# A change to a kernel

A Trainium2 kernel in raw Bass. Each change is traced through the code before it is run; then its result is given, and at the end why.

## The inputs

From the reference program:

~~~python
kernel_name = 'mk_macaron_d1_jaxref_r8_d6fcc6'
~~~

The reference program's inputs, by name, type and shape:

~~~text
L0_attn_x: float32 [32, 256, 128]
L0_attn_Wq: float32 [128, 128]
L0_attn_bq: float32 [128]
L0_attn_Wk: float32 [128, 128]
L0_attn_bk: float32 [128]
L0_attn_Wv: float32 [128, 128]
L0_attn_bv: float32 [128]
L0_attn_Wo: float32 [128, 128]
L0_attn_bo: float32 [128]
L0_attn_phase_modulators: float32 [16, 16]
L0_attn_interference_weights: float32 [16]
L0_ffn_cn_w1: float32 [128, 128]
L0_ffn_cn_b1: float32 [128]
L0_ffn_cn_w2: float32 [128, 64]
L0_ffn_cn_b2: float32 [64]
L0_ffn_cn_w3: float32 [64, 32]
L0_ffn_cn_b3: float32 [32]
L0_ffn_cn_w4: float32 [32, 1]
L0_ffn_cn_b4: float32 [1]
L0_ffn_gc_w1: float32 [128, 64]
L0_ffn_gc_b1: float32 [64]
L0_ffn_gc_w2: float32 [64, 32]
L0_ffn_gc_b2: float32 [32]
L0_ffn_gc_w3: float32 [32, 1]
L0_ffn_gc_b3: float32 [1]
L0_ffn_adaptive_range: float32 [1]
~~~

## The kernel

This version passes the check below. Parts that the changes do not touch are left out, as marked.

~~~python
from contextlib import ExitStack
import numpy as np
import concourse.bass as bass
from concourse import mybir
ALU = mybir.AluOpType
ACT = mybir.ActivationFunctionType
AX = mybir.AxisListType
F32 = mybir.dt.float32
I32 = mybir.dt.int32
U32 = mybir.dt.uint32
P = 128
BATCH, SEQ = 32, 256
TOKENS = BATCH * SEQ
TILES = TOKENS // P
HEADS, HD, WL = 16, 8, 16
GROUPS, HPG = 4, 4
STRIP = 32
QUADS, BPQ = BATCH // 4, 4
QTOK = BPQ * SEQ
BANK = 512
# ... lines 21 to 26 left out
_WIDTHS = [
# ... lines 28 to 31 left out
    ("bo", P), ("wo", GROUPS * P),
# ... lines 33 to 40 left out
COL, PARAM_COLS = _columns(_WIDTHS)
# ... lines 42 to 45 left out
def col(params, name, k=0, n=None):
    a, w = COL[name] if name in COL else EARLY[name]
    return params[:, a + k:a + k + (w if n is None else n)]
class Store:
    pass
class Load:
    def __init__(self, nc, ctx, s, x_in, params_in, early_in):
        def sem(name):
            return ctx.enter_context(nc.semaphore(name))
        params_loaded, early_loaded = sem("params_loaded"), sem("early_loaded")
        ones_set, squares_ready, sums_ready = sem("ones_set"), sem("squares_ready"), sem("sums_ready")
        angle_ready, sine_ready, step = sem("angle_ready"), sem("sine_ready"), sem("load_step")
        early = ctx.enter_context(nc.sbuf_tensor("early", [P, EARLY_COLS], F32))
        scratch = ctx.enter_context(nc.sbuf_tensor("guard_scratch", [P, 5 * P], F32))
        angle = ctx.enter_context(nc.sbuf_tensor("guard_angle", [P, 3, HEADS * WL], F32))
        turns = ctx.enter_context(nc.sbuf_tensor("guard_turns", [P, HEADS * WL], I32))
        tops = ctx.enter_context(nc.sbuf_tensor("guard_tops", [P, 4], F32))
        psum = ctx.enter_context(nc.psum_tensor("guard_psum", [P, BANK], F32))
# ... lines 64 to 71 left out
        def vector(dve):
# ... lines 73 to 75 left out
            for k, name in enumerate(("wq", "wk", "bq", "bk")):
# ... lines 77 to 80 left out
            nc.vector.tensor_scalar(angle[:, 0, :], pm, 1.0 / np.pi, 0.5, ALU.mult, ALU.add).then_inc(step, 1)
# ... lines 82 to 87 left out
            nc.vector.scalar_tensor_tensor(out=angle[:, 0, :], in0=angle[:, 1, :], scalar=-hi, in1=pm,
                                           op0=ALU.mult, op1=ALU.add).then_inc(step, 1)
            dve.wait_ge(step, 4)
            nc.vector.scalar_tensor_tensor(out=angle[:, 2, :], in0=angle[:, 1, :], scalar=-(np.pi - hi),
                                           in1=angle[:, 0, :], op0=ALU.mult, op1=ALU.add).then_inc(step, 1)
            dve.wait_ge(step, 5)
            nc.vector.tensor_scalar(angle[:, 0, :], angle[:, 2, :], np.pi / 2, None, ALU.add).then_inc(angle_ready, 1)
# ... lines 95 to 100 left out
            for k in range(2):
                nc.vector.scalar_tensor_tensor(out=scratch[:, (k + 3) * P:(k + 4) * P],
                                               in0=scratch[:, (k + 3) * P:(k + 4) * P], scalar=2.0,
                                               in1=scratch[:, (k + 1) * P:(k + 2) * P],
                                               op0=ALU.mult, op1=ALU.add).then_inc(step, 1)
            dve.wait_ge(step, 9)
            nc.vector.tensor_reduce(tops[:, 0:2], scratch[:, 3 * P:5 * P].rearrange("p (a b) -> p a b", a=2),
                                    AX.X, ALU.max).then_inc(step, 1)
# ... lines 109 to 122 left out
            pe.wait_ge(ones_set, 2)
            pe.wait_ge(squares_ready, 1)
            nc.tensor.matmul(psum[:, 0:2 * P], scratch[:, 0:P], scratch[:, P:3 * P], start=True,
                             stop=True).then_inc(sums_ready, 1)
        def scalar(act):
            act.wait_ge(angle_ready, 1)
            nc.scalar.activation(angle[:, 1, :], angle[:, 0, :], ACT.Sin).then_inc(sine_ready, 1)
            act.wait_ge(sine_ready, 1)
        def vector_late(dve):
            dve.wait_ge(params_loaded, 16)
            ar = col(s.params, "arange")
            nc.vector.tensor_scalar(s.ffn_consts[:, 0:1], ar, 0.3, None, ALU.mult).then_inc(step, 1)
            nc.vector.tensor_scalar(s.ffn_consts[:, 1:2], ar, 0.7, None, ALU.mult).then_inc(step, 1)
            nc.vector.tensor_scalar(s.ffn_consts[:, 2:3], col(s.params, "b4"), 0.5, None, ALU.mult).then_inc(step, 1)
            nc.vector.tensor_scalar(s.ffn_consts[:, 3:4], col(s.params, "gb3"), 0.5, None, ALU.mult).then_inc(step, 1)
            dve.wait_ge(step, 18)
        self.params_loaded = params_loaded
        self.sync, self.vector, self.tensor, self.scalar, self.vector_late = sync, vector, tensor, scalar, vector_late
ST = 16
STEPS = CYCLES * TILES // ST
NORM_GROUPS = TILES // 8
class Norm:
    def __init__(self, nc, ctx, s, tag, psum, bank, keep=None, tiles_of=None):
        def sem(name):
            return ctx.enter_context(nc.semaphore(f"{name}_{tag}"))
        def sb(name, shape):
            return ctx.enter_context(nc.sbuf_tensor(f"{name}_{tag}", shape, F32))
        self.nc, self.s = nc, s
# ... lines 151 to 157 stand in the diff
        self.held = NORM_GROUPS if keep is not None else 2
        self.normed = keep if keep is not None else sb("ln_normed", [P, 16, P])
        tiles = (5, 2, 1) if keep is not None else (5, 3, 0)
        self.tiles = [tiles] * NORM_GROUPS if tiles_of is None else tiles_of
        self.psum, self.bank = psum, bank
    def moments_of(self, dve, g):
        nc = self.nc
        if g:
            dve.wait_ge(self.moments_ready, 8 * g)
        for k in range(8):
            nc.vector.bn_stats(self.stats[:, k, :], self.s.x[:, 8 * g + k, :]).then_inc(self.stats_ready, 1)
        for k in range(8):
            dve.wait_ge(self.stats_ready, 8 * g + k + 1)
            nc.vector.bn_aggr(self.moments[:, 8 * g + k, :], self.stats[:, k, :]).then_inc(self.moments_ready, 1)
    def tiles_for(self, g, engine):
        first = sum(self.tiles[g][:engine])
        return range(first, first + self.tiles[g][engine])
    def root(self, act, g, n=1):
        t = slice(8 * g, 8 * (g + n))
        act.wait_ge(self.moments_ready, 8 * (g + n))
        self.nc.scalar.activation(self.std[:, t], self.moments[:, t, 1], ACT.Sqrt,
                                  bias=self.s.eps[:]).then_inc(self.std_ready, n)
    def scalars(self, dve, g, n=1):
        t = slice(8 * g, 8 * (g + n))
        dve.wait_ge(self.std_ready, g + n)
        self.nc.vector.reciprocal(self.rstd[:, t], self.std[:, t]).then_inc(self.rstd_ready, n)
        dve.wait_ge(self.rstd_ready, g + n)
        self.nc.vector.scalar_tensor_tensor(out=self.shift[:, t], in0=self.moments[:, t, 0], scalar=-1.0,
                                            in1=self.rstd[:, t], op0=ALU.mult, op1=ALU.mult
                                            ).then_inc(self.scalars_ready, n)
        for k in range(g, g + n):
            self.normalise_dve(dve, k)
    def normalise_dve(self, dve, g):
        if self.tiles[g][2]:
            self.await_scalars(dve, g)
            for k in self.tiles_for(g, 2):
                ins = self.nc.vector.tensor_scalar(*self.tile(g, k), ALU.mult, ALU.add)
            ins.then_inc(self.dve_normed, 1)
    def await_scalars(self, eng, g):
        eng.wait_ge(self.scalars_ready, g + 1)
        if g >= self.held:
            eng.wait_ge(self.turned_ready, g - 1)
    def tile(self, g, k):
        t = 8 * g + k
        return (self.normed[:, 8 * (g % self.held) + k, :], self.s.x[:, t, :], self.rstd[:, t:t + 1],
                self.shift[:, t:t + 1])
    def normalise_pool(self, pool, g):
        self.await_scalars(pool, g)
        for k in self.tiles_for(g, 0):
            ins = self.nc.gpsimd.tensor_scalar(*self.tile(g, k), ALU.mult, ALU.add)
        ins.then_inc(self.pool_normed, 1)
    def normalise_act(self, act, g):
        self.await_scalars(act, g)
        for k in self.tiles_for(g, 1):
            dst, rows, rstd, shift = self.tile(g, k)
            ins = self.nc.scalar.activation(dst, rows, ACT.Identity, bias=shift, scale=rstd)
        ins.then_inc(self.act_normed, 1)
    def turn(self, pe, g):
        pe.wait_ge(self.pool_normed, g + 1)
        pe.wait_ge(self.act_normed, g + 1)
        if self.tiles[g][2]:
            pe.wait_ge(self.dve_normed, sum(1 for n in self.tiles[:g + 1] if n[2]))
        if g >= 2:
            pe.wait_ge(self.ft_ready, g - 1)
        for k in range(8):
            b = self.bank + 2 * (g % 2) + k // 4
# ... lines 224 to 229 stand in the diff
        n = 2 * BANK
        if sums is None:
            ins = self.nc.scalar.copy(self.s.ft[:, g * n:(g + 1) * n], self.psum[:, b:b + 2, :].rearrange("p a q -> p (a q)"))
        else:
            for k in range(4):
                q = slice((k % 2) * SEQ, (k % 2 + 1) * SEQ)
                ins = self.nc.scalar.activation(self.s.ft[:, g * n + k * SEQ:g * n + (k + 1) * SEQ],
                                                self.psum[:, b + k // 2, q], ACT.Identity,
                                                accum_out=sums[:, 4 * g + k:4 * g + k + 1])
        ins.then_inc(self.ft_ready, 1)
def norm_phase(nc, s, tag, normed, inputs=None):
    with ExitStack() as ctx:
        psum = ctx.enter_context(nc.psum_tensor(f"ln_psum_{tag}", [P, 4, BANK], F32))
        norm = Norm(nc, ctx, s, tag, psum, 0, normed)
        load = Load(nc, ctx, s, *inputs) if inputs else None
        block = ctx.enter_context(nc.Block())
        def vector(dve):
            for g in range(NORM_GROUPS + 1):
                if g < NORM_GROUPS:
                    if load:
                        dve.wait_ge(s.x_loaded[g * s.x_chunks // NORM_GROUPS], 16)
                    norm.moments_of(dve, g)
                if g:
                    norm.scalars(dve, g - 1)
        def scalar(act):
            for g in range(NORM_GROUPS + 2):
                if g < NORM_GROUPS:
                    norm.root(act, g)
                if 1 <= g <= NORM_GROUPS:
                    norm.normalise_act(act, g - 1)
                if g >= 2:
                    norm.put(act, g - 2, s.row_sums)
            act.wait_ge(norm.ft_ready, NORM_GROUPS)
        def gpsimd(pool):
            for g in range(NORM_GROUPS):
                norm.normalise_pool(pool, g)
        def tensor(pe):
            for g in range(NORM_GROUPS):
                norm.turn(pe, g)
# ... lines 269 to 307 left out
def ffn_phase(nc, s, tag, normed, out):
    with ExitStack() as ctx:
        def sem(name):
            return ctx.enter_context(nc.semaphore(f"{name}_{tag}"))
        def sb(name, shape):
            return ctx.enter_context(nc.sbuf_tensor(f"{name}_{tag}", shape, F32))
        g_mm, g_act, base_ready = sem("g_mm"), sem("g_act"), sem("base_ready")
        l1_ready, h1_ready, l2_ready, h2_ready = sem("l1_ready"), sem("h1_ready"), sem("l2_ready"), sem("h2_ready")
        l3_ready, h3_ready, l4_ready, tanh_ready = sem("l3_ready"), sem("h3_ready"), sem("l4_ready"), sem("tanh_ready")
        coef_ready, prod_ready, rows_ready, rows_kept = (sem("coef_ready"), sem("prod_ready"), sem("rows_ready"),
                                                         sem("rows_kept"))
        turned_ready, ft_ready, half_added, x_ready, stored = (sem("turned_ready"), sem("ft_ready"), sem("half_added"),
                                                               sem("x_ready"), sem("stored"))
        g1, g2, gt, base = (sb("gc_h1", [P, BATCH]), sb("gc_h2", [P, BATCH]), sb("gc_tanh", [P, BATCH]),
                            sb("gc_base", [P, BATCH]))
        h1, h3 = sb("h1", [P, 4, BANK]), sb("h3", [P, BANK])
        h2 = sb("h2", [P, 4, BANK])
# ... lines 325 to 327 left out
        psum = ctx.enter_context(nc.psum_tensor(f"ffn_psum_{tag}", [P, 8, BANK], F32))
        L1, L2, L3, L4, TURN = 0, 2, 4, 5, 6
        norm = Norm(nc, ctx, s, tag + "_next", psum, 2) if out is None else None
        block = ctx.enter_context(nc.Block())
# ... lines 332 to 336 left out
        def chunk_cols(t, c, n=1):
            return bass.ds((t % 4) * (4 * BANK) + c * BANK, n * BANK)
        def iterations(eng, body, context_layer=None):
            for t in range(4):
                body(t, 0, t, False, t % 2)
                if context_layer is not None and t < 3:
# ... lines 343 to 351 left out
        def _(pe):
            def context_layer(k):
                if k:
                    pe.wait_ge(g_act, k)
                w, rows, hidden = (("gw1", P, s.row_sums), ("gw2", 64, g1), ("gw3", STRIP, g2))[k]
                nc.tensor.matmul(psum[0:(64, STRIP, P)[k], TURN + k % 2, 0:BATCH], col(p, w)[0:rows, :],
                                 hidden[0:rows, :], start=True, stop=True).then_inc(g_mm, 1)
            def turn(t, half, odd):
                if half == 0:
                    pe.wait_ge(rows_ready, t - 3)
                if not isinstance(t, int) or t > 4 or half:
                    pe.wait_ge(ft_ready, (t - 4) * 2 + half)
# ... lines 364 to 366 left out
                ins.then_inc(turned_ready, 1)
            def body(t, lo, hi, turns, odd):
# ... lines 369 to 378 left out
                if turns:
                    turn(t, 0, odd)
# ... lines 381 to 388 left out
                if turns:
                    turn(t, 1, odd)
# ... lines 391 to 402 left out
            def layer1(t, half, turns):
                if turns:
                    pe.wait_ge(ft_ready, (t - 4) * 2 + half + 1)
                for c in (2 * half, 2 * half + 1):
                    ins = nc.tensor.matmul(psum[:, L1 + c % 2, :], col(p, "w1"), s.ft[:, chunk_cols(t, c)],
# ... lines 408 to 410 left out
            if norm:
                for g in range(NORM_GROUPS):
                    norm.turn(pe, g)
        @block.scalar
        def _(act):
# ... lines 416 to 423 left out
            def put(t, half):
                act.wait_ge(turned_ready, (t - 4) * 2 + half + 1)
                nc.scalar.copy(s.ft[:, chunk_cols(t, 2 * half, 2)],
                               psum[:, TURN:TURN + 2, :].rearrange("p a q -> p (a q)")).then_inc(ft_ready, 1)
            def body(t, lo, hi, turns, odd):
# ... lines 429 to 435 left out
                if turns:
                    put(t, 0)
# ... lines 438 to 441 left out
                if turns:
                    put(t, 1)
# ... lines 444 to 455 left out
            if norm:
                for g in range(NORM_GROUPS + 2):
                    if g < NORM_GROUPS:
                        norm.root(act, g)
                    if 1 <= g <= NORM_GROUPS:
                        norm.normalise_act(act, g - 1)
                    if g >= 2:
                        norm.put(act, g - 2)
                act.wait_ge(norm.ft_ready, NORM_GROUPS)
        @block.gpsimd
        def _(pool):
# ... lines 467 to 470 left out
            if norm:
                for g in range(NORM_GROUPS):
                    norm.normalise_pool(pool, g)
        @block.vector
        def _(dve):
            dve.wait_ge(g_act, 3)
            nc.vector.tensor_scalar(base[:], gt[:], s.ffn_consts[:, 1:2], 0.1, ALU.mult, ALU.add).then_inc(base_ready, 1)
            dve.wait_ge(base_ready, 1)
            def product(u, first):
# ... lines 480 to 483 left out
                nc.vector.scalar_tensor_tensor(out=coef[:].rearrange("p (b o) -> p b o", o=2),
# ... lines 485 to 487 left out
                                               op0=ALU.mult, op1=ALU.add).then_inc(coef_ready, 1)
# ... lines 489 to 493 left out
            TWIST = ((0, 2, ALU.add), (1, 3, ALU.subtract), (2, 0, ALU.subtract), (3, 1, ALU.add))
            def cycle(u, first):
                product(u, first)
                if not (isinstance(u, int) and u < 2):
                    dve.wait_ge(rows_kept, u - 1)
                    dve.wait_ge(turned_ready, (u - 1) * 2)
# ... lines 500 to 508 left out
            with dve.Fori(STEPS - 8, STEPS - 4) as u:
# ... lines 510 to 512 left out
                nc.vector.scalar_tensor_tensor(out=xs, in0=fresh[:, fresh_tiles(u), :], scalar=0.5, in1=xs,
                                               op0=ALU.mult, op1=ALU.add).then_inc(half_added, 1)
            def last_cycle(u, k):
# ... lines 516 to 519 left out
                for dst, src, op in TWIST:
                    part = xs[:, :, dst * STRIP:(dst + 1) * STRIP]
                    ins = nc.vector.scalar_tensor_tensor(out=part, in0=prod[:, :, src * STRIP:(src + 1) * STRIP],
                                                         scalar=(0.5 if op == ALU.add else -0.5), in1=part,
                                                         op0=ALU.mult, op1=ALU.add)
                ins.then_inc(x_ready, 1)
            for k in range(4):
                last_cycle(STEPS - 4 + k, k)
                if norm:
                    dve.wait_ge(x_ready, k + 1)
                    for g in (2 * k, 2 * k + 1):
                        norm.moments_of(dve, g)
                    if k:
                        for g in (2 * k - 2, 2 * k - 1):
                            norm.scalars(dve, g)
            if norm:
                for g in (NORM_GROUPS - 2, NORM_GROUPS - 1):
                    norm.scalars(dve, g)
        @block.sync
        def _(sp):
            if out is None:
# ... lines 541 to 547 left out
BODIES = QUADS * GROUPS
PAIRS, HPP = 2, 2
# ... lines 550 to 573 left out
def slot_of(turn, phase):
    return (phase * len(TURNS) + turn) % 4
def slots_of(c, phase):
    return [slot_of(n, phase) for n, at in enumerate(TURNS) if at == c]
AT = (("st1", (1, 1, 2, 3)), ("k", (4,)), ("q", (5,)), ("turn", (7,)), ("v", (8,)), ("wo", (9,)),
      ("nat", (10, 11, 12, 12, 16, 17, 20, 20)), ("peak", (22,)), ("st0", (24, 24, 28, 28)))
AT_FIRST = (("natx", (0, 0, 1, 1)), ("peakx", (2, 2)), ("st1", (3, 3, 4, 4)), ("k", (5,)), ("q", (6,)), ("v", (8,))) + AT[6:]
def plan_of(first, last):
    plan = [[] for _ in range(CELLS)]
    for kind, cells in AT_FIRST if first else AT:
        for n, c in enumerate(cells):
# ... lines 585 to 594 left out
            elif kind in ("turn", "wo") and not first:
# ... lines 596 to 611 left out
def attention_phase(nc, s):
    with ExitStack() as ctx:
        def sem(name):
            return ctx.enter_context(nc.semaphore(name))
        def sb(name, shape, dt=F32):
            return ctx.enter_context(nc.sbuf_tensor(name, shape, dt))
        staged, work_ready, work_used = sem("staged"), sem("work_ready"), sem("work_used")
        exp_done, vec_exp_done, cell_done = sem("exp_done"), sem("vec_exp_done"), sem("cell_done")
        pass_done, pv_used, v_ready = sem("pass_done"), sem("pv_used"), sem("v_ready")
        zeros_set, sums_ready, fold_step, folded = sem("zeros_set"), sem("z_ready"), sem("fold_step"), sem("folded")
        wo_staged, part_ready = sem("wo_staged"), sem("part_ready")
        rows = sb("rows", [P, QTOK])
        gp = sb("gp", [P, GCOLS])
        wo_now = sb("wo_now", [STRIP + 1, P])
        km = sb("km", [P, BPQ, SEQ])
        qs = sb("qs", [P, BPQ, SEQ])
        v_next = sb("v_next", [P, BPQ, 2, HPG, STRIP])
        v_now = sb("v_now", [P, BPQ, 2, HPG, STRIP])
        peak = sb("peak", [P, BPQ, 2, P])
        st = s.big[:].rearrange("p (h j b x) f -> p h j b (x f)", h=PAIRS, j=HPP, b=BPQ)
        v_const = sb("v_const", [P, BPQ, 2, PAIRS, STRIP])
        ex = sb("ex", [P, VEC_SLOT + 1, BPQ, 2, SEQ])
        bits = sb("bits", [P, BPQ * BANK], U32)
        frac = sb("frac", [P, BPQ * BANK], U32)
        turned = sb("turned", [P, WL // 2, 8, STRIP])
        sums = sb("sums", [P, WL // 2, 8, HPP])
        gain = sb("gain", [P, WL // 2, 8, HPP])
        part = sb("part", [P, 8, HPP, HD])
        att = sb("att", [P, 8, STRIP])
        att_t = sb("att_t", [STRIP + 1, BPQ, SEQ])
# ... lines 642 to 648 stand in the diff
            for n in range(BODIES):
                body(n, n == 0, n == BODIES - 1, n % GROUPS)
        def taken(eng):
            return eng.If(eng.value_load(s.cos_is_one[0:1, 0:1], min_val=0, max_val=1) == 1)
        def zero(x):
            return isinstance(x, int) and x <= 0
        @block.gpsimd
        def _(pool):
            with taken(pool):
                nc.gpsimd.memset(peak[:], 0.0).then_inc(zeros_set, 1)
                nc.gpsimd.memset(v_next[:], 0.0).then_inc(zeros_set, 1)
                pool.wait_ge(zeros_set, 2)
                nc.gpsimd.memset(att_t[STRIP:STRIP + 1], 1.0 / GROUPS).then_inc(zeros_set, 1)
                pool.wait_ge(zeros_set, 3)
                for j in range(HPG):
                    at = (j % HPP) * V1 + HD
                    nc.gpsimd.memset(v_next[:, :, :, j, at:at + 1], 1.0).then_inc(zeros_set, 1)
                for g in range(NORM_GROUPS):
                    norm.normalise_pool(pool, g)
        @block.sync
        def _(sp):
            with taken(sp):
                def stage(i, used):
                    if used is not None:
                        sp.wait_ge(work_used, used)
                    sp.dma_start(gp[:], s.groups_in[:, bass.ds((i % GROUPS) * GCOLS, GCOLS)]).then_inc(staged, 16)
                    sp.dma_start(rows[:], s.ft[:, bass.ds((i // GROUPS) * QTOK, QTOK)]).then_inc(staged, 16)
                stage(0, None)
                stage(1, PROLOGUE.index(("v", 0)) + 1)
                stage(2, bursts_before(0) + place("v", 0, True, False) + 1)
                with sp.Fori(1, BODIES - 2) as i:
                    stage(i + 2, bursts_before(i) + (place("v", 0, False, False) + 1))
        @block.scalar
        def _(act):
            with taken(act):
                scale = act.alloc_register("channel_scale")
                nc.scalar.activation(table_call[:], s.eps[:], ACT.Exp)
                def body(i, first, last, phase):
                    for turn, c in enumerate(TURNS):
                        pair, within = c // PAIR_CELLS, c % PAIR_CELLS
                        slot = slot_of(turn, phase)
                        k = sorted(slots_of(c, phase)).index(slot)
                        w = 2 * (within // HPP) + k
                        act.reg_load(scale, s.chan_scale[0:1, bass.ds(
                            phase * (HPG * WL) + (pair * HPP + c % HPP) * WL + w, 1)].bitcast(I32))
                        if turn == 0:
                            act.wait_ge(work_used, PROLOGUE.index(("st", (0, BPQ - 1))) + 1 if first else bursts_before(i))
                        elif within == 0 and TURNS[turn - 1] != c:
                            act.wait_ge(work_used, bursts_before(i) + (place("st", (1, BPQ - 1), first, last) + 1))
                        read = TURNS[turn - 4]
                        if turn >= 4:
                            act.wait_ge(cell_done, i * CELLS + (read + 1))
                        elif not first:
                            act.wait_ge(cell_done, (i - 1) * CELLS + (read + 1))
                        nc.scalar.activation(ex[:, slot].rearrange("p b k q -> p (b k q)"),
                                             st[:, pair, c % HPP].rearrange("p b q -> p (b q)"), ACT.Exp,
                                             scale=scale).then_inc(exp_done, 1)
                body_loop(body)
                act.wait_ge(exp_done, BODIES * ACT_BODY)
# ... lines 708 to 718 stand in the diff
            with taken(pe):
                def burst(kind, k, n, slot, i, first, last):
                    if not isinstance(n, int) or n >= 2:
                        pe.wait_ge(work_used, n - 1)
                    n0 = bursts_before(i) if not zero(i + 1) else 0
                    def at(kind, k):
                        return PROLOGUE.index((kind, k)) if zero(i + 1) else place(kind, k, first, last)
                    if kind in ("k", "q"):
                        if kind == "k":
                            pe.wait_ge(staged, (i + 1) * 32 + 32)
                        w = gp[:, GK:GK + P] if kind == "k" else gp[:, GQ:GQ + P]
                        for t in range(2):
                            ins = nc.tensor.matmul(psum[:, slot + t, :], w, rows[:, t * BANK:(t + 1) * BANK],
                                                   start=True, stop=True)
                    elif kind == "v":
                        for t in range(8):
                            ins = nc.tensor.matmul(psum[:, slot, t * STRIP:(t + 1) * STRIP],
                                                   rows[:, t * P:(t + 1) * P], gp[:, GV:GV + STRIP],
                                                   start=(t == 0), stop=(t == 7), skip_group_check=True)
                    elif kind in ("nat", "natx"):
                        h, b = k
                        if k == (0, 0):
                            pe.wait_ge(work_used, n0 + (at("q", 0) + 1))
                        for qc in range(2):
                            for jj in range(HPP):
                                strip = slice((h * HPP + jj) * STRIP, (h * HPP + jj + 1) * STRIP)
                                ins = nc.tensor.matmul(psum[:, slot + jj, qc * SEQ:(qc + 1) * SEQ],
# ... lines 746 to 768 left out
                    elif kind == "turn":
# ... lines 770 to 773 left out
                    elif kind == "wo":
                        pe.wait_ge(work_used, n if last else n0 + (at("turn", 0) + 1))
# ... lines 776 to 781 left out
                def pv(i, c, phase):
# ... lines 783 to 794 left out
                    bank = PV + (c // HPP) % 4
                    for kc in range(2):
                        for b in range(BPQ):
                            ins = nc.tensor.matmul(psum[STRIP * b:STRIP * (b + 1), bank, :],
# ... lines 799 to 801 left out
                    if c in OFFLOADED:
                        power = (bits, frac)[order % 2][:].bitcast(F32).rearrange("p (b k q) -> p b k q", b=BPQ, k=2)
                        for kc in range(2):
                            for b in range(BPQ):
                                ins = nc.tensor.matmul(psum[STRIP * b:STRIP * (b + 1), bank, SEQ:2 * SEQ],
# ... lines 807 to 809 left out
                for n, (kind, k) in enumerate(PROLOGUE):
                    burst(kind, k, n, 2 * (n % 2), -1, False, False)
                def body(i, first, last, phase):
                    n0, u = bursts_before(i), 0
                    for c, bursts in enumerate(plan_of(first, last)):
                        for kind, k in bursts:
                            burst(kind, k, n0 + u, 2 * (u % 2), i, first, last)
# ... lines 817 to 819 left out
                n0 = bursts_before(BODIES - 1) + 6
                pe.wait_ge(pv_used, BODIES * WL)
                norm.turn(pe, 0)
                burst("turn", 0, n0, 0, BODIES, False, True)
                norm.turn(pe, 1)
                burst("wo", 0, n0 + 1, 2, BODIES, False, True)
                for g in range(2, NORM_GROUPS):
                    norm.turn(pe, g)
        @block.vector
        def _(dve):
            with taken(dve):
                def evacuate(kind, k, n, slot, i, first, last):
                    dve.wait_ge(work_ready, n + 1)
                    banks = psum[:, slot:slot + 2, :]
                    n0 = bursts_before(i) if not zero(i + 1) else 0
                    def at(kind, k):
                        return PROLOGUE.index((kind, k)) if zero(i + 1) else place(kind, k, first, last)
                    if kind == "k":
                        dve.wait_ge(staged, (i + 1) * 32 + 32)
                        ins = nc.vector.tensor_scalar(km[:].rearrange("p b q -> p (b q)"),
                                                      banks.rearrange("p a q -> p (a q)"), gp[:, GKA:GKA + 1], None, ALU.add)
                    elif kind == "q":
                        ins = nc.vector.tensor_scalar(qs[:].rearrange("p b q -> p (b q)"),
                                                      banks.rearrange("p a q -> p (a q)"), gp[:, GQB:GQB + 1], None, ALU.add)
                    elif kind == "v":
# ... lines 845 to 847 left out
                        for jj in range(HPP):
                            ins = nc.vector.tensor_tensor(to[:, :, :, jj, jj * V1:jj * V1 + HD], src[:, :, :, jj, :],
                                                          bias[:, :, :, jj, :].to_broadcast([P, 8, PAIRS, HD]), ALU.add)
                    elif kind in ("nat", "natx"):
                        h, b = k
                        to = peak[:, b].rearrange("p c (j s) -> p j c s", s=STRIP)[:, h * HPP:(h + 1) * HPP, :, 0]
                        ins = nc.vector.tensor_reduce(to, banks.rearrange("p j (c q) -> p j c q", c=2), AX.X, ALU.max,
                                                      negate=True)
                    elif kind == "peak":
                        dve.wait_ge(work_used, n0 + (at("q", 0) + 1))
                        strips = slice(0, P // 2 if zero(i + 1) else P)
                        all_q = qs[strips].rearrange("p b q -> p (b q)")
                        ins = nc.vector.tensor_tensor(all_q, all_q, psum[strips, slot:slot + 2, :].rearrange("p a q -> p (a q)"),
                                                      ALU.add)
                    elif kind == "peakx":
                        dve.wait_ge(work_used, PROLOGUE.index(("q", 0)) + 1)
                        some_q = qs[P // 2:P, 2 * k:2 * k + 2].rearrange("p b q -> p (b q)")
                        ins = nc.vector.tensor_tensor(some_q, some_q, psum[P // 2:P, slot, :], ALU.add)
# ... lines 866 to 872 left out
                    elif kind == "turn":
# ... lines 874 to 876 left out
                    elif kind == "wo":
                        cols = s.x[:, bass.ds(((i - 1) // GROUPS) * (2 * BPQ), 2 * BPQ), :].rearrange("p t f -> p (t f)")
                        dve.wait_ge(work_used, n - 2)
                        ins = nc.vector.tensor_tensor(cols, cols, banks.rearrange("p a q -> p (a q)"), ALU.add)
                    ins.then_inc(work_used, 1)
                def exp_pass(name, i, order):
# ... lines 883 to 890 left out
                    if name == "I":
# ... lines 892 to 898 left out
                        nc.vector.tensor_scalar(whole[:], st[:, h, c % HPP].rearrange("p b q -> p (b q)"), factor,
                                                float(EXP_TOP), ALU.mult, ALU.add).then_inc(pass_done, 1)
# ... lines 901 to 906 left out
                    elif name == "Q":
                        dve.wait_ge(pass_done, n + 2)
                        nc.vector.scalar_tensor_tensor(out=e, in0=m, scalar=QM, in1=m, op0=ALU.add,
                                                       op1=ALU.mult).then_inc(pass_done, 1)
                    elif name == "W":
                        dve.wait_ge(pass_done, n + 3)
                        nc.vector.scalar_tensor_tensor(out=m, in0=m, scalar=QW, in1=power, op0=ALU.add,
# ... lines 914 to 917 left out
                    else:
                        dve.wait_ge(pass_done, n + 5)
                        nc.vector.scalar_tensor_tensor(out=e, in0=e, scalar=QQ, in1=m, op0=ALU.add,
# ... lines 921 to 923 left out
                def transpose_out(i, g):
# ... lines 925 to 928 left out
                    nc.vector.transpose(turned[:, 2 * (g % 4):2 * (g % 4) + 2].rearrange("p w c s -> p (w c s)"),
                                        psum[:, PV + g % 4, :]).then_inc(pv_used, 1)
# ... lines 931 to 946 left out
                def tree(i, half):
                    h = i * 4 + half
                    n = i * 16 + half * 4
                    for k, n8 in enumerate((32, 16)):
                        dve.wait_ge(fold_step, n + 2 + k)
                        nc.vector.tensor_tensor(flat[:, 0:n8, 0:HPP * V1 - 1], flat[:, 0:n8, 0:HPP * V1 - 1],
                                                flat[:, n8:2 * n8, 0:HPP * V1 - 1], ALU.add).then_inc(fold_step, 1)
# ... lines 954 to 956 left out
                    if half % 2 == 0:
                        nc.vector.tensor_tensor(to, *pair, ALU.add).then_inc(folded, 1)
                    else:
                        nc.vector.tensor_tensor(part[:], *pair, ALU.add).then_inc(part_ready, 1)
                        dve.wait_ge(part_ready, i * 2 + (half + 1) // 2)
                        dve.wait_ge(folded, h)
                        nc.vector.tensor_tensor(to, to, part[:], ALU.add).then_inc(folded, 1)
                def stage_wo(i):
                    nc.vector.tensor_copy(wo_now[:], p[0:STRIP + 1, bass.ds(COL["wo"][0] + ((i - 1) % GROUPS) * P, P)]
# ... lines 966 to 974 left out
                for n, (kind, k) in enumerate(PROLOGUE):
# ... lines 976 to 979 left out
                    evacuate(kind, k, n, 2 * (n % 2), -1, False, False)
                for h in range(PAIRS):
                    stage_v(h, PROLOGUE.index(("v", 0)) + 1)
                def body(i, first, last, phase):
                    n0, u = bursts_before(i), 0
                    for c, bursts in enumerate(plan_of(first, last)):
                        for kind, k in bursts:
                            if kind == "turn":
                                stage_wo(i)
                            evacuate(kind, k, n0 + u, 2 * (u % 2), i, first, last)
                            u += 1
                        if c == 6 and not first:
                            dve.wait_ge(cell_done, i * CELLS)
                            stage_v(1, bursts_before(i))
                        if c == 31 and not last:
                            dve.wait_ge(cell_done, i * CELLS + PAIR_CELLS)
                            stage_v(0, n0 + (place("v", 0, first, last) + 1))
                        if c == 3 and not first:
                            weight(i - 1, 3)
                        elif c % 8 == 3 and c > 3:
                            weight(i, c // 8 - 1)
                        if c == 4 and not first:
                            tree(i - 1, 3)
                        elif c % 8 == 4 and c > 4:
                            tree(i, c // 8 - 1)
                        if c % 2 == 0 and c >= 4:
                            transpose_out(i, (c - 4) // 2)
                        elif c % 2 == 0 and not first:
                            transpose_out(i - 1, WL - 2 + c // 2)
                        for name, order in PASSES_IN[c]:
                            exp_pass(name, i, order)
                        if last and c in MOMENTS_IN:
                            dve.wait_ge(work_used, n0)
                            norm.moments_of(dve, MOMENTS_IN.index(c))
                body_loop(body)
                transpose_out(BODIES - 1, WL - 2)
                norm.scalars(dve, 0, NORM_GROUPS - 1)
                transpose_out(BODIES - 1, WL - 1)
                weight(BODIES - 1, 3)
# ... lines 1019 to 1029 stand in the diff
            return ctx.enter_context(nc.semaphore(name))
        def sb(name, shape, dt=F32):
            return ctx.enter_context(nc.sbuf_tensor(name, shape, dt))
        g_staged, g_projected, g_operands = sem("g_staged"), sem("g_projected"), sem("g_operands")
        g_scores, g_angles, g_sines = sem("g_scores"), sem("g_angles"), sem("g_sines")
        g_shifted, g_exps, g_mixed = sem("g_shifted"), sem("g_exps"), sem("g_mixed")
        g_turned, g_probs, g_heads_out, g_head_in = sem("g_turned"), sem("g_probs"), sem("g_heads_out"), sem("g_head_in")
        g_att_turned, g_att_in, g_result, g_added = (sem("g_att_turned"), sem("g_att_in"), sem("g_result"),
                                                     sem("g_added"))
        rows, gp = sb("g_rows", [P, SEQ]), sb("g_params", [P, GCOLS])
        all_groups, g_loaded = sb("g_groups", [P, GROUPS * GCOLS]), sem("g_loaded")
        km, qs, v = sb("g_k", [P, SEQ]), sb("g_q", [P, SEQ]), sb("g_v", [P, 2, HD])
        qk = sb("g_qk", [P, 2, SEQ])
        t, angle, whole = sb("g_t", [P, 2, SEQ]), sb("g_angle", [P, 2, SEQ]), sb("g_whole", [P, 2, SEQ])
        turns = sb("g_turns", [P, 2, SEQ], I32)
        sine, x = sb("g_sine", [P, 2, SEQ]), sb("g_x", [P, 2, SEQ])
        e, mix = sb("g_e", [P, 2, SEQ]), sb("g_mix", [P, 2, SEQ])
        negmax, total, gain = sb("g_negmax", [P, 2]), sb("g_total", [P, 2]), sb("g_gain", [P, 2, 2])
        probs = sb("g_probs_t", [P, 2, SEQ])
        att, att_t = sb("g_att", [P, 2, P]), sb("g_att_t", [STRIP, 2, GROUPS, P])
        psum = ctx.enter_context(nc.psum_tensor("g_psum", [P, 8, BANK], F32))
        KQ, V, QK, PT, OUT, AT, RES = 0, 1, 2, 3, 4, 5, 7
        block = ctx.enter_context(nc.Block())
        p = s.params
        def loops(eng, head, channel, head_end, batch_end):
            flag = eng.value_load(s.cos_is_one[0:1, 0:1], min_val=0, max_val=1)
            with eng.If(flag == 0):
                with eng.Fori(0, BATCH) as b:
# ... lines 1058 to 1071 left out
        def _(dve):
            def done():
                nc.vector.drain()
            def head(b, h, n):
                dve.wait_ge(g_loaded, 16)
                nc.vector.tensor_copy(gp[:], all_groups[:, bass.ds((h // HPG) * GCOLS, GCOLS)]).then_inc(g_staged, 1)
                nc.vector.tensor_copy(rows[:], s.ft[:, bass.ds(b * SEQ, SEQ)]).then_inc(g_staged, 1)
# ... lines 1079 to 1081 left out
                nc.vector.tensor_scalar(km[:], psum[:, KQ, 0:SEQ], p[:, bass.ds(j + COL["strip_mask"][0], 1)],
                                        gp[:, bass.ds(j + GKB, 1)], ALU.mult, ALU.add).then_inc(g_operands, 1)
                nc.vector.tensor_scalar(qs[:], psum[:, KQ, SEQ:2 * SEQ], gp[:, GQB:GQB + 1], None,
                                        ALU.add).then_inc(g_operands, 1)
                bias = gp[:, bass.ds(j * HD + GBV, HD)].rearrange("p (o d) -> p o d", o=1).to_broadcast([P, 2, HD])
                src = psum[:, V, 0:2 * STRIP].rearrange("p (k c) -> p k c", k=2)[:, :, bass.ds(j * HD, HD)]
                nc.vector.tensor_tensor(v[:], src, bias, ALU.add).then_inc(g_operands, 1)
# ... lines 1089 to 1092 left out
            def channel(h, w, r):
# ... lines 1094 to 1097 left out
                nc.vector.tensor_scalar(whole[:], angle[:], 0.5 / np.pi, 0.25, ALU.mult, ALU.add)
# ... lines 1099 to 1103 left out
                for part in (6.28125, 2 * np.pi - 6.28125):
                    nc.vector.scalar_tensor_tensor(out=angle[:], in0=whole[:], scalar=-part, in1=angle[:],
                                                   op0=ALU.mult, op1=ALU.add)
                    done()
                nc.vector.tensor_scalar(angle[:], angle[:], np.pi / 2, None, ALU.add)
# ... lines 1109 to 1118 left out
                nc.vector.tensor_reduce(negmax[:], x[:], AX.X, ALU.max, negate=True).then_inc(g_shifted, 1)
# ... lines 1120 to 1124 left out
                for a in range(2):
                    nc.vector.scalar_tensor_tensor(out=mix[:, a, :], in0=e[:, a, :], scalar=gain[:, 1, a:a + 1],
                                                   in1=mix[:, a, :], op0=ALU.mult, op1=ALU.add).then_inc(g_mixed, 1)
# ... lines 1128 to 1134 left out
            def batch_end(b):
# ... lines 1136 to 1140 left out
                nc.vector.tensor_tensor(cols, cols, col(p, "bo").rearrange("p (o f) -> p o f", o=1)
                                        .to_broadcast([P, 2, P]), ALU.add)
                done()
                dve.wait_ge(g_result, b + 1)
                nc.vector.tensor_tensor(cols, cols, psum[:, RES, 0:2 * P].rearrange("p (a f) -> p a f", a=2),
                                        ALU.add).then_inc(g_added, 1)
# ... lines 1147 to 1158 left out
        def _(pe):
# ... lines 1160 to 1187 left out
            def batch_end(b):
# ... lines 1189 to 1195 left out
                for a in range(2):
                    for g in range(GROUPS):
                        ins = nc.tensor.matmul(psum[:, RES, a * P:(a + 1) * P], att_t[:, a, g, :],
                                               col(p, "wo", g * P, P)[0:STRIP, :], start=(a == 0 and g == 0),
# ... lines 1200 to 1203 left out
def build(nc, x_in, params_in, early_in, groups_in, out):
    with ExitStack() as ctx:
        def sb(name, shape, dt=F32):
            return ctx.enter_context(nc.sbuf_tensor(name, shape, dt))
        s = Store()
        s.x_chunks = 8
        s.x_loaded = [ctx.enter_context(nc.semaphore(f"x_loaded_{c}")) for c in range(s.x_chunks)]
# ... lines 1211 to 1213 left out
        s.ft = sb("ft", [P, TOKENS])
        s.big = sb("big", [P, TILES, P])
# ... lines 1216 to 1219 left out
        s.row_sums = sb("row_sums", [P, BATCH])
        s.eps = sb("eps", [P, 1])
        s.cos_is_one = sb("cos_is_one", [1, 1], I32)
        norm_phase(nc, s, "a", s.big, (x_in, params_in, early_in))
        ffn_phase(nc, s, "a", s.big, None)
        attention_phase(nc, s)
        attention_general_phase(nc, s)
        norm_phase(nc, s, "general", s.big)
        ffn_phase(nc, s, "c", s.big, out)
# ... lines 1229 to 1233 left out
def lay_out(d):
    f = np.float32
    par, early = np.zeros((P, PARAM_COLS), f), np.zeros((P, EARLY_COLS), f)
    def put(name, value, rows=P):
        array, a = (par, COL[name][0]) if name in COL else (early, EARLY[name][0])
        array[:rows, a:a + value.shape[-1]] = value
    put("ident", np.eye(P, dtype=f))
# ... lines 1241 to 1243 left out
    put("strip_mask", mask)
    put("w1", d["cn_w1"])
    put("w2", d["cn_w2"])
    put("b1", d["cn_b1"][:, None])
    put("b2", np.concatenate([d["cn_b2"]] * 2)[:, None])
    put("b3", np.concatenate([d["cn_b3"]] * 4)[:, None])
    put("b4", np.broadcast_to(d["cn_b4"], (P, 1)))
# ... lines 1251 to 1254 left out
    put("gw1", d["gc_w1"])
    put("gw2", d["gc_w2"], 64)
    put("gw3", np.broadcast_to(d["gc_w3"], (STRIP, P)), STRIP)
    put("gb1", d["gc_b1"][:, None], 64)
    put("gb2", d["gc_b2"][:, None], STRIP)
    put("gb3", np.broadcast_to(d["gc_b3"], (P, 1)))
    put("arange", np.broadcast_to(d["adaptive_range"], (P, 1)))
    put("wq", d["Wq"])
    put("wk", d["Wk"])
    put("bq", np.broadcast_to(d["bq"], (P, P)))
    put("bk", np.broadcast_to(d["bk"], (P, P)))
    put("bo", np.broadcast_to(d["bo"], (P, P)))
    put("iw", np.broadcast_to(d["interference_weights"], (P, WL)))
    put("pm", np.broadcast_to(d["phase_modulators"].T.reshape(-1), (P, HEADS * WL)))
    put("wo", d["Wo"].reshape(GROUPS, STRIP, P).transpose(1, 0, 2).reshape(STRIP, GROUPS * P), STRIP)
    par[STRIP, COL["wo"][0]:COL["wo"][0] + GROUPS * P] = np.tile(d["bo"], GROUPS)
# ... lines 1271 to 1299 left out
~~~

## The check

Each version is built for the chip and then run in the instruction-level simulator with its race detector on. The run must end, and the outputs must be finite and agree with the reference within bounds. A version can fail by a data race, a semaphore race, a deadlock, NaN or inf, wrong values, a read of memory that it has not written, or a refusal by the build. The simulator fills memory that was never written with NaN and refuses most reads of bytes that still belong to an earlier tile. The race detector takes semaphore waits and drains, with what follows from them, as order. Queue order serves between TensorE's matmuls and transposes, except in the row-tile case below; on another engine it does not order a compute instruction's write after an earlier compute instruction's read, whatever the distance. It also counts as data races, when nothing orders them, two engines on one PSUM bank and 32-partition quadrant, reads included; two matmuls from different row tiles of one tiling mode into one bank and quadrant; and two Pool instructions in which different Q7 cores both read or both write the same 16 partitions, the cores being counted from each operand's start partition. A wait on an engine's compute instruction covers its earlier compute instructions. Most reads of SBUF or PSUM bytes last written under another tensor's name are refused, padding included.

## Change 1, to the kernel above

~~~diff
--- before.py
+++ after.py
@@ -151,7 +151,7 @@
         self.stats_ready, self.moments_ready, self.std_ready = sem("stats_ready"), sem("moments_ready"), sem("std_ready")
         self.rstd_ready, self.scalars_ready = sem("rstd_ready"), sem("scalars_ready")
         self.pool_normed, self.act_normed, self.dve_normed = sem("pool_normed"), sem("act_normed"), sem("dve_normed")
-        self.turned_ready, self.ft_ready = sem("ln_turned_ready"), sem("ln_ft_ready")
+        self.turned_ready, self.ft_ready, self.summed = sem("ln_turned_ready"), sem("ln_ft_ready"), sem("ln_summed")
         self.stats, self.moments = sb("ln_stats", [P, 8, 6]), sb("ln_moments", [P, TILES, 2])
         self.std, self.rstd = sb("ln_std", [P, TILES]), sb("ln_rstd", [P, TILES])
         self.shift = sb("ln_shift", [P, TILES])
@@ -224,6 +224,12 @@
             ins = self.nc.tensor.transpose(self.psum[:, b, (k % 4) * P:(k % 4 + 1) * P],
                                            self.normed[:, 8 * (g % self.held) + k, :], col(self.s.params, "ident"))
         ins.then_inc(self.turned_ready, 1)
+    def row_sums(self, dve, g):
+        dve.wait_ge(self.ft_ready, g + 1)
+        self.nc.vector.tensor_reduce(self.s.row_sums[:, 4 * g:4 * g + 4],
+                                     self.s.ft[:, g * 2 * BANK:(g + 1) * 2 * BANK].rearrange("p (k q) -> p k q", k=4),
+                                     AX.X, ALU.add
+                                     ).then_inc(self.summed, 1)
     def put(self, act, g, sums=None):
         act.wait_ge(self.turned_ready, g + 1)
         b = self.bank + 2 * (g % 2)
@@ -642,7 +648,7 @@
         table_call = sb("table_call", [P, 1])
         psum = ctx.enter_context(nc.psum_tensor("att_psum", [P, 8, BANK], F32))
         PV = 4
-        norm = Norm(nc, ctx, s, "c", psum, PV, s.big, [(6, 2, 0)] * (NORM_GROUPS - 1) + [(3, 2, 3)])
+        norm = Norm(nc, ctx, s, "c", psum, PV, s.big, [(5, 3, 0)] * (NORM_GROUPS - 1) + [(3, 2, 3)])
         block = ctx.enter_context(nc.Block())
         p = s.params
         def body_loop(body):
@@ -708,11 +714,11 @@
                 norm.root(act, 0, NORM_GROUPS - 1)
                 norm.normalise_act(act, 0)
                 for g in range(1, NORM_GROUPS + 1):
-                    if g == NORM_GROUPS - 1:
-                        norm.root(act, g)
+                    if g == NORM_GROUPS - 2:
+                        norm.root(act, NORM_GROUPS - 1)
                     if g < NORM_GROUPS:
                         norm.normalise_act(act, g)
-                    norm.put(act, g - 1, s.row_sums)
+                    norm.put(act, g - 1)
                 act.wait_ge(norm.ft_ready, NORM_GROUPS)
         @block.tensor
         def _(pe):
@@ -1019,11 +1025,18 @@
                 tree(BODIES - 1, 3)
                 stage_wo(BODIES)
                 n0 = bursts_before(BODIES - 1) + 6
-                for u, kind in enumerate(("turn", "wo")):
-                    evacuate(kind, 0, n0 + u, 2 * (u % 2), BODIES, False, True)
+                evacuate("turn", 0, n0, 0, BODIES, False, True)
+                norm.row_sums(dve, 0)
+                evacuate("wo", 0, n0 + 1, 2, BODIES, False, True)
+                norm.row_sums(dve, 1)
                 dve.wait_ge(work_used, n0 + 2)
                 norm.moments_of(dve, NORM_GROUPS - 1)
+                for g in range(2, NORM_GROUPS - 3):
+                    norm.row_sums(dve, g)
                 norm.scalars(dve, NORM_GROUPS - 1)
+                for g in range(NORM_GROUPS - 3, NORM_GROUPS):
+                    norm.row_sums(dve, g)
+                dve.wait_ge(norm.summed, NORM_GROUPS)
 def attention_general_phase(nc, s):
     with ExitStack() as ctx:
         def sem(name):
~~~

### Trace

1. Hunks in order.
- Semaphore hunk: adds `self.summed`, one more semaphore named `ln_summed_<tag>` in every Norm.
- Method hunk: adds `row_sums(dve, g)`, a VectorE `tensor_reduce` from `s.ft` columns g*1024 to (g+1)*1024 into `s.row_sums[:, 4g:4g+4]`.
- Split hunk: attention groups 0 to 6 go from (6,2,0) to (5,3,0); group 7 stays (3,2,3).
- ScalarE tail: `root(act, 7)` moves from g==7 to g==6, and `put` loses `s.row_sums`.
- VectorE tail: the evacuation loop is unrolled, with eight `row_sums` calls placed around it, around `moments_of(7)` and around `scalars(7)`, plus a last wait on `summed`.

2. Constants. TILES = 8192/128 = 64 and NORM_GROUPS = 8. `keep` is `s.big`, so `held` = 8 and `if g >= self.held` never applies.

3. Split. Does every tile still have exactly one writer? For g = 0 to 6, Pool takes range(0,5), ScalarE takes range(5,8) and VectorE takes an empty range. For g = 7 the ranges are 0-2, 3-4 and 5-7. All eight tiles are covered once. `turn` waits on `dve_normed` only where `n[2]` is nonzero, so its target for g = 7 is 1, and `normalise_dve(7)` increments once. The counts agree.

4. Tile 8g+5 of `s.big` is now written by ScalarE. `s.big` was also the exp source through `st`. Could an earlier read be open? ScalarE's own exp reads are closed by `act.wait_ge(exp_done, BODIES * ACT_BODY)`, which is printed before the tail. VectorE's accesses through `st` precede `scalars(dve, 0, 7)` on its queue, and `await_scalars` waits on `scalars_ready`, which VectorE increments; a wait on an engine's compute instruction covers its earlier compute instructions. The input tile of `s.x` had its moments taken by that same VectorE chain. The new writer is ordered like tiles 6 and 7 already were.

5. `put(act, g-1)` now takes the `sums is None` branch: a copy of `psum[:, b:b+2, :]`, [P, 1024], into `s.ft[:, g*1024:(g+1)*1024]`. b is 4 or 6, so banks 4-5 or 6-7 are read. The shapes match at 1024 columns. ScalarE may read fp32 PSUM, as the Trainium skill's PSUM page states. `put` waits `turned_ready >= g+1`, and `turn(g)` for g >= 2 waits `ft_ready >= g-1`, which is the completion of put(g-2) on the same pair of banks. The single increment sits on the only instruction, so no bank overlap between TensorE and ScalarE is opened. VectorE's own reads of banks 4-7 in `transpose_out` end before turn(0), by `pe.wait_ge(pv_used, BODIES * WL)`.

6. The new reduce. Input is `rearrange("p (k q) -> p k q", k=4)` over 1024 columns, giving [P,4,256], and q = 256 = SEQ. AX.X gives [P,4]. The old code summed column runs k*SEQ into `sums[:, 4*g+k]`, so the meaning is the same. Groups 0 to 7 fill columns 0 to 31, all BATCH columns. Both operands are fp32 in SBUF and the reduction runs along the free dimension, which VectorE supports. Is `s.ft` written before it is read? `dve.wait_ge(self.ft_ready, g + 1)` demands put(g), and ScalarE completes puts one increment each in group order.

7. Are all eight groups summed? Explicit 0 and 1, then range(2, 5) = 2, 3, 4, then range(5, 8) = 5, 6, 7. `summed` reaches 8, and `dve.wait_ge(norm.summed, NORM_GROUPS)` waits for 8. The waits match the increments exactly, and only VectorE touches that semaphore.

8. Start of the tail: can `row_sums(0)` stall a chain that needs VectorE? TensorE does turn(0), burst turn, turn(1), burst wo. put(0) needs turned_ready 1, which needs pool_normed 1 and act_normed 1; both rest on `scalars_ready`, raised to 7 earlier. ScalarE gives normalise(0), normalise(1), put(0). Nothing there waits for the wo evacuation. `row_sums(0)` clears. TensorE's burst wo waits `work_used >= n0+1`, given by the turn evacuation ahead of `row_sums(0)`. The evacuation keeps slots 0 and 2, the values 2*(u%2) produced.

9. `row_sums(1)` wants ft_ready 2. ScalarE at g = 2 does normalise(2), then put(1), needing turned_ready 2. turn(1) stands before burst wo and has no ft wait. This clears without `moments_of(7)`.

10. Middle: the hoisted root could close a cycle. At g = 6 ScalarE has done puts 0 to 4, so ft_ready reaches 5, and then `root(7)` waits `moments_ready >= 64`. VectorE reaches `moments_of(7)` after only `row_sums(1)`, needing ft_ready 2, and its own `moments_ready >= 56`. The 64 therefore arrives. Then row_sums 2, 3, 4 need ft_ready 3, 4, 5, all issued before ScalarE's root. For put(4), turn(4) needs act_normed 5, pool_normed 5 and ft_ready 3, all available.

11. `scalars(dve, 7)` waits `std_ready >= 8`: 7 from root(0,7) plus 1 from the hoisted root. ScalarE then does normalise(6), put(5), and at g = 7 normalise(7), waiting `scalars_ready >= 8`. VectorE has passed row_sums(4) and issues scalars(7) without any further put, so that is met. Pool normalise(7) is met by the same count. Afterwards row_sums 5, 6, 7 need ft_ready 6, 7, 8: put(5) at g = 6, put(6) at g = 7 and put(7) at g = 8, where the ScalarE loop ends. No wait points backwards.

12. Data of the hoisted root: it reads `moments[:, 56:64, 1]`, and the count 64 follows all eight `bn_aggr` of group 7. `moments_of(7)` still follows `dve.wait_ge(work_used, n0 + 2)`, so the wo update of `s.x` has landed. `std[:, 56:64]` has no other reader until `std_ready` 8.

13. WAR and overlap for the new accesses. `s.ft` group g is written once in the tail, and VectorE reads it after that; the next puts write other columns. `s.row_sums` is no longer written by ScalarE here, so it has a single writer with disjoint columns. Its next reader is the `gw1` context matmul of the later ffn block. The VectorE stream waits its last reduce before leaving, which also covers its ft reads before any later ft writer. The block-exit code and the omitted end of `norm_phase` are not printed; printed lines use the same hand-over for other buffers.

14. Resources. One semaphore per Norm is small against the 256 on the core, of which some are reserved, and SBUF and PSUM are unchanged. The method `row_sums` lives on Norm while the buffer is on `self.s`, so the names do not collide. In norm_phase `put(..., s.row_sums)` still uses the accumulator, and its `summed` is simply unused.

15. Weighing. The riskiest new points are the VectorE read of `s.ft`, closed by `dve.wait_ge(self.ft_ready, g + 1)`, and the possible cycle with the hoisted `root(7)`. The counts leave no fault. The remaining doubt is in omitted lines and block-exit handling. The forecast is that the version passes.

Verdict before the run: it passes the check (chance of passing: 91 in 100).

### Result

The version passed the check. It also gave the right result on a Trainium2 chip.

## Why change 1 passed

A near version failed with a data race:

~~~text
PsumBankConflict: PSUM bank conflict (core 0): DVE READ(att_psum) and the earlier Activation READ(att_psum) both use PSUM bank 4, partitions 0-31, and nothing orders them: the earlier instruction is Activation instruction #2073 and engine DVE is only synchronized with Activation instructions through #2069.
Prior Instruction I-7913 : ACT TensorCopy wait:S[ln_turned_ready_c]>=1 out=[dt.float32@ft_set:[[8192, 128], [1, 1024]]] in=[dt.float32@att_psum_set+2048:[[4096, 128], [1, 1024]]]  update:S[ln_ft_ready_c]++1
[cut]
~~~

From that version to this one:

~~~diff
--- before.py
+++ after.py
@@ -160,5 +160,4 @@
         tiles = (5, 2, 1) if keep is not None else (5, 3, 0)
         self.tiles = [tiles] * NORM_GROUPS if tiles_of is None else tiles_of
-        self.sums_by_dve = tiles_of is not None
         self.psum, self.bank = psum, bank
     def moments_of(self, dve, g):
@@ -221,6 +220,4 @@
         if g >= 2:
             pe.wait_ge(self.ft_ready, g - 1)
-            if self.sums_by_dve:
-                pe.wait_ge(self.summed, g - 1)
         for k in range(8):
             b = self.bank + 2 * (g % 2) + k // 4
@@ -229,8 +226,8 @@
         ins.then_inc(self.turned_ready, 1)
     def row_sums(self, dve, g):
-        dve.wait_ge(self.turned_ready, g + 1)
-        b = self.bank + 2 * (g % 2)
+        dve.wait_ge(self.ft_ready, g + 1)
         self.nc.vector.tensor_reduce(self.s.row_sums[:, 4 * g:4 * g + 4],
-                                     self.psum[:, b:b + 2, :].rearrange("p a (k q) -> p (a k) q", k=2), AX.X, ALU.add
+                                     self.s.ft[:, g * 2 * BANK:(g + 1) * 2 * BANK].rearrange("p (k q) -> p k q", k=4),
+                                     AX.X, ALU.add
                                      ).then_inc(self.summed, 1)
     def put(self, act, g, sums=None):
~~~

The easiest place to break is where VectorE takes the row sums that ScalarE's accumulator used to produce. The same turned tiles sit in PSUM banks 4-5 or 6-7 while `put` copies them out.

This version keeps VectorE off those banks. `row_sums` opens with `dve.wait_ge(self.ft_ready, g + 1)`, and its reduce reads `self.s.ft[:, g * 2 * BANK:(g + 1) * 2 * BANK]` in SBUF, which `put(g)` has finished writing. `turn` may then reuse a bank pair on `ft_ready >= g - 1` alone, since ScalarE is its only reader in the norm tail.

The near version waited on `turned_ready` and reduced `self.psum[:, b:b + 2, :]`. `put(0)` waits for that same count, so both readers were released together. The message names the ScalarE copy: wait `ln_turned_ready_c` >= 1, input offset 2048 = 4 × 512, which is bank 4, hence g = 0. The VectorE instruction is not printed; it is likely the reduce of `row_sums(0)`. Its `summed` wait in `turn` protected later TensorE writes and did not order the two readers.

The deciding rule is in the message and also in the Trainium skill's PSUM page: two engines on one bank and quadrant collide, reads against reads included. The near version on a chip: not run.

The trace in hindsight. Steps 6 and 15 decided it: the reduce reads `s.ft` behind `ft_ready >= g + 1`. No step names the ScalarE-VectorE bank conflict that this source avoids; step 5 treats TensorE against ScalarE and the earlier `transpose_out` reads.

Step 10's "after only `row_sums(1)`" is incomplete: VectorE also passes both evacuations and `work_used >= n0 + 2`. Steps 8 and 9 show that these clear, so the cycle argument stands. The counts 56, 64, 5 and 8 recount correctly.

Step 13 passes over `norm_phase(nc, s, "general", s.big)`, whose `put` can also write `s.row_sums`. Steps 13 and 14 lean on left-out block-exit code and an uncounted semaphore total; the result settles both for this build.

To carry over. When a reduction moves from the engine that evacuates PSUM to another engine, check whether the new reader touches the same bank and quadrant as the evacuation with nothing ordering them, since two reads also collide; reading the evacuated SBUF copy behind the evacuation's own semaphore avoids it.
